# A change to a kernel

A Trainium2 kernel in raw Bass. Each change is traced through the code before it is run; then its result is given, and at the end why.

## The inputs

The reference program's inputs, by name, type and shape:

~~~text
x: float32 [3125, 256]
src: int32 [50000]
dst: int32 [50000]
edge_type_64: int32 [50000]
L0_gnn_fc1_w: float32 [256, 256]
L0_gnn_attn_l1: float32 [8, 32]
L0_gnn_attn_r1: float32 [8, 32]
L0_gnn_bias1: float32 [256]
L0_gnn_fc2_w: float32 [256, 256]
L0_gnn_attn_l2: float32 [1, 256]
L0_gnn_attn_r2: float32 [1, 256]
L0_gnn_bias2: float32 [256]
L0_gnn_wb0: float32 [256, 256]
L0_gnn_bb0: float32 [256]
L0_gnn_wb1: float32 [256, 512]
L0_gnn_bb1: float32 [256]
L1_gnn_query_emb: float32 [256]
L1_gnn_Wq: float32 [256, 256]
L1_gnn_bq: float32 [256]
L1_gnn_Wk: float32 [256, 256]
L1_gnn_bk: float32 [256]
L1_gnn_Wv: float32 [256, 256]
L1_gnn_bv: float32 [256]
L1_gnn_rel_w: float32 [64, 64]
L1_gnn_Wo: float32 [256, 256]
L1_gnn_bo: float32 [256]
L1_gnn_gamma: float32 [256]
L1_gnn_beta: float32 [256]
~~~

## The kernel

This version passes the check below. Parts that the changes do not touch are left out, as marked.

~~~python
import numpy as np
import concourse.bass as bass
from concourse import mybir
# ... lines 4 to 9 stand in the diff
P = 128
N, E, D, R = 3125, 50000, 256, 64
BLOCKS = -(-N // P)
NP = BLOCKS * P
TILES = -(-E // P)
TCH = -(-TILES // P)
GROUP = 8
SLOTS = 4
STEP = GROUP * SLOTS
ITEMS = -(-(TILES + BLOCKS - 1) // STEP) * STEP
GROUPS = ITEMS // GROUP
TURNS = ITEMS // STEP
ICH = -(-ITEMS // P)
LAST = ITEMS - (ICH - 1) * P
H1, H2, H3 = 8, 1, 4
UB = 5
PIECE = 23
ROW = 16
BTURNS = BLOCKS // UB
BIG = 1.0e30
PAD_DST = NP - 1
DEG = D + H1
AW = DEG + 1
EPS = 1e-5
class Count:
    def __init__(self, sem):
        self.sem, self.n, self.turn, self.per, self.at = sem, 0, None, 0, 0
    def enter(self, turn, per):
        self.turn, self.per, self.at = turn, per, self.n
    def leave(self, turns):
        assert self.n - self.at == self.per, (self.n - self.at, self.per)
        self.n = self.at + self.per * turns
        self.turn = None
    def add(self, k=1):
        self.n += k
    def value(self):
        return self.n if self.turn is None else self.turn * self.per + self.n
def graph_layers(nc, a, out):
    ctx = ExitStack()
    with ctx:
        def sb(name, shape, dt=F32):
            return ctx.enter_context(nc.sbuf_tensor(name, shape, dt))
        def sem(name):
            return ctx.enter_context(nc.semaphore(name))
        def dram(name, shape, dt=F32):
            return nc.dram_tensor(name, shape, dt).ap()
        tab_feat1 = dram("tab_feat1", (NP, D))
        tab_feat2 = dram("tab_feat2", (NP, D))
        tab_k = dram("tab_k", (NP, D))
# ... lines 59 to 71 stand in the diff
        src_hi = sb("src_hi", [P, ITEMS])
        block_dst = sb("block_dst", [P, ITEMS])
        block_i = sb("block_i", [P, ITEMS], I32)
        el = sb("el", [P, BLOCKS * H1])
        er = sb("er", [P, BLOCKS, H1])
# ... lines 77 to 83 stand in the diff
        rows = sb("rows", [P, SLOTS, GROUP, D])
        index_slot = sb("index_slot", [P, SLOTS, GROUP], I32)
        w_a = sb("w_a", [P, 2, 3 * D])
        w_b = sb("w_b", [P, 2, D])
        w_el = sb("w_el", [P, 2, 2, H1])
        bias_row = sb("bias_row", [1, 3 * D])
# ... lines 90 to 98 stand in the diff
            for n in sizes:
                got.append(arena[:, at:at + n])
                at += n
            assert at <= ARENA
            return got
        ps = ctx.enter_context(nc.psum_tensor("ps", [P, 8, 512], F32))
        v = views(3 * TCH * P, 3 * TCH * P, TCH * ITEMS, TCH * ITEMS, ITEMS, 4 * ITEMS, 4 * TCH * P, 12 * TCH)
        tiles_i = v[0].bitcast(I32).rearrange("p (a c e) -> p a c e", a=3, c=TCH)
        tiles_f = v[1].rearrange("p (a c e) -> p a c e", a=3, c=TCH)
        sel = v[2].rearrange("p (c i) -> p c i", c=TCH)
# ... lines 109 to 115 stand in the diff
        falls = v[2].rearrange("p (c e) -> p c e", c=TCH)
        sort_cols = v[3].bitcast(I32).rearrange("p (k t) -> p k t", k=4)
        sort_dst, sort_level, sort_rank = (v[4][:, k * TILES:(k + 1) * TILES] for k in range(3))
        sort_less = v[5].rearrange("p (t e) -> p t e", e=P)
        sort_row_i = v[6][:, 0:2 * P].bitcast(I32).rearrange("p (s e) -> p s e", s=2)
        sort_row, sort_same = v[6][:, 2 * P:3 * P], v[6][:, 3 * P:4 * P]
        sort_back = v[7].bitcast(I32)
# ... lines 123 to 137 stand in the diff
        h_t = v[2].rearrange("p (j k n) -> p j k n", j=UB, k=2)
        stage = v[3].rearrange("p (j a d) -> p j a d", j=UB, a=2)
        h_n = v[4].rearrange("p (j d) -> p j d", j=UB)
        tmp_n = v[5].rearrange("p (j d) -> p j d", j=UB)
# ... lines 142 to 148 left out
        order_flag = sb("order_flag", [1, 1], I32)
# ... lines 150 to 159 left out
        rows_stored = sem("item_rows_stored")
# ... lines 161 to 167 left out
        node_dve = sem("node_products_read_dve")
# ... lines 169 to 171 left out
        gathered = [sem(f"rows_gathered{s}") for s in range(SLOTS)]
        slot_claimed = sem("rows_slot_claimed")
        stats_made = sem("row_statistics_made")
        slot_used = [sem(f"rows_used{s}") for s in range(SLOTS)]
        bcast_in = [sem(f"item_rows_broadcast{s}") for s in range(2)]
        onehot_made = [sem(f"onehot_made{s}") for s in range(2)]
        score_mm = [sem(f"score_products_made{s}") for s in range(2)]
        score_read = [sem(f"score_products_read{s}") for s in range(2)]
        pair_mm = sem("pair_products_made")
# ... lines 181 to 194 left out
        def begin(eng, name, others):
            k = STAGES.index(name)
            for o in others:
                if k:
                    eng.wait_ge(phase[o], k)
# ... lines 200 to 202 left out
        def nth(u, s):
            return u * (SLOTS // 2) + s // 2
        HALF = GROUPS // 2
        @block.sync
        def _(sp):
            def end():
                sp.sem_inc(phase["sp"], 1)
            sp.wait_ge(consts, 1)
            full, tail = E // P, E % P
            for k, name in enumerate(["src", "dst", "edge_type_64"]):
                v = a[name]
                w = v[0:(TCH - 1) * P * P].rearrange("(c p e) -> p c e", c=TCH - 1, e=P)
                sp.dma_start(tiles_i[:, k, 0:TCH - 1, :], w).then_inc(edges_in, 16)
                m = full - (TCH - 1) * P
                w = v[(TCH - 1) * P * P:full * P].rearrange("(p e) -> p e", e=P)
                sp.dma_start(tiles_i[0:m, k, TCH - 1, :], w).then_inc(edges_in, 16)
                w = v[full * P:E].rearrange("(p e) -> p e", p=1)
                sp.dma_start(tiles_i[m:m + 1, k, TCH - 1, 0:tail], w).then_inc(edges_in, 16)
            after = a["dst"][1:E]
            m = full - (TCH - 1) * P
            w = after[0:(TCH - 1) * P * P].rearrange("(c p e) -> p c e", c=TCH - 1, e=P)
            sp.dma_start(next_i[:, 0:TCH - 1, :], w).then_inc(edges_in, 16)
            w = after[(TCH - 1) * P * P:full * P].rearrange("(p e) -> p e", e=P)
            sp.dma_start(next_i[0:m, TCH - 1, :], w).then_inc(edges_in, 16)
            w = after[full * P:E - 1].rearrange("(p e) -> p e", p=1)
            sp.dma_start(next_i[m:m + 1, TCH - 1, 0:tail - 1], w).then_inc(edges_in, 16)
            sp.wait_ge(order_known, 1)
            unsorted = sp.value_load(order_flag[0:1, 0:1], min_val=0, max_val=1)
            with sp.If(unsorted != 0):
                sp.wait_ge(sort_done, 1)
                with nc.allow_non_contiguous_dma(reason="only for edges out of order"):
                    for k, name in enumerate(["src", "dst", "edge_type_64"]):
# ... lines 235 to 238 left out
                with nc.sync.Fori(0, full // 2) as t:
                    for k in range(2):
                        sp.wait_ge(sort_row_used[k], t)
                        row = a["dst"][bass.ds(t * (2 * P) + k * P, P)]
                        sp.dma_start(sort_row_i[:, k], row.partition_broadcast(P)).then_inc(sort_row_in[k], 16)
                sp.wait_ge(sort_done, 2)
                row = a["dst"][full * P:E]
                sp.dma_start(sort_row_i[:, 0, 0:tail], row.partition_broadcast(P)).then_inc(sort_row_in[0], 16)
                sp.wait_ge(sort_done, 3)
                for c in range(TCH):
# ... lines 249 to 252 left out
                sp.wait_ge(sort_back_used, TCH)
            sp.dma_start(w_a[:, :, 0:D], halves(a["fc1_t"])).then_inc(weights_in[0], 16)
            sp.dma_start(w_a[:, :, D:2 * D], halves(a["wb0_t"])).then_inc(weights_in[0], 16)
            sp.dma_start(bias_row[:, D:2 * D], a["bb0"]).then_inc(weights_in[0], 16)
# ... lines 257 to 265 stand in the diff
                def turn(t, b0):
                    for j in range(UB):
                        if loads:
                            sp.wait_ge(node_mm, t + turns_before)
                            sp.wait_ge(node_dve, t + turns_before)
                            loads(j, b0 + j)
                    if stores:
                        sp.wait_ge(node_act, t + (turns_before + 1))
                        for j in range(UB):
                            stores(j, b0 + j)
                with nc.sync.Fori(0, BTURNS) as t:
                    turn(t, t * UB)
            begin(sp, "node1", ["dve", "pe", "act"])
            for k, name in enumerate(["attn_l1", "attn_r1"]):
                sp.dma_start(attn[:, k, :], a[name].broadcast_to([P, D])).then_inc(weights_in[0], 16)
            def load_xt(j, b):
                sp.dma_start(x_t[:, j], x_t_d[:, :, bass.ds(b * P, P)]).then_inc(x_loaded[j], 16)
            def load_x(j, b):
                sp.dma_start(x_n[:, j], a["x"][bass.ds(b * P, P), :]).then_inc(x_loaded[j], 16)
            def load_v(j, b):
                sp.dma_start(stage[:, j, 1], tab_v[bass.ds(b * P, P), :]).then_inc(x_loaded[j], 16)
            def store(table, part):
                def go(j, b):
                    sp.dma_start(table[bass.ds(b * P, P), :], stage[:, j, part]).then_inc(node_stored[j], 16)
# ... lines 290 to 298 left out
            end()
            def score_rows(layer, name, first):
                begin(sp, name, ["dve", "pe", "act"])
                flat = [rows_d[x].rearrange("i e -> (i e)") for x in (first, "block_dst")]
                with nc.sync.Fori(0, TURNS) as u:
                    for s in range(SLOTS):
                        sp.wait_ge(onehot_made[s % 2], nth(u, s) + layer * HALF)
                        for k in range(2):
                            row = flat[k][bass.ds(u * (STEP * P) + s * GROUP * P, GROUP * P)]
                            sp.dma_start(bcast[:, s % 2, k], row.partition_broadcast(P)).then_inc(bcast_in[s % 2], 16)
                end()
            def seg_rows(name, heads, chunks):
# ... lines 311 to 313 left out
                for h in range(heads):
                    sp.dma_start(seg[0][h * chunks:(h + 1) * chunks, 0:n], row).then_inc(seg_in, 16)
# ... lines 316 to 321 left out
            sp.dma_start(w_a[:, :, 0:D], halves(a["fc2_t"])).then_inc(weights_in[1], 16)
            sp.dma_start(w_a[:, :, D:2 * D], halves(a["wb1_t"][D:2 * D, :])).then_inc(weights_in[1], 16)
# ... lines 324 to 336 left out
            for k, name in enumerate(["wq", "wk", "wv"]):
                sp.dma_start(w_a[:, :, k * D:(k + 1) * D], halves(a[name])).then_inc(weights_in[2], 16)
# ... lines 339 to 342 left out
            sp.dma_start(rel_sb[:], a["rel"]).then_inc(weights_in[2], 16)
# ... lines 344 to 350 left out
            begin(sp, "final", ["dve", "pe", "act"])
# ... lines 352 to 355 left out
            def final_turn(t, b0, last):
                for j in range(UB):
                    sp.wait_ge(node_dve, t + 3 * BTURNS)
                    load_v(j, b0 + j)
                sp.wait_ge(node_dve, t + (3 * BTURNS + 1))
                for j in range(UB):
                    m = N - (BLOCKS - 1) * P if last and j == UB - 1 else P
                    sp.dma_start(out[bass.ds((b0 + j) * P, m), :], h_n[0:m, j]).then_inc(node_stored[j], 16)
            with nc.sync.Fori(0, BTURNS - 1) as t:
# ... lines 365 to 368 left out
        def _(pool):
            step = Count(pool_step)
            def did(ins):
                ins.then_inc(pool_step, 1)
                step.add()
                pool.wait_ge(pool_step, step.value())
            did(nc.gpsimd.memset(tiles_i[:, :, TCH - 1, :], 0))
            did(nc.gpsimd.memset(tiles_i[:, 1, TCH - 1, :], PAD_DST))
            did(nc.gpsimd.memset(next_i[:, TCH - 1, :], PAD_DST))
            pool.sem_inc(consts, 1)
            nc.gpsimd.memset(ones[:], 1.0)
            nc.gpsimd.memset(eps_col[:], EPS)
            did(nc.gpsimd.memset(ident[:], 0.0))
            nc.gpsimd.affine_select(out=ident[:], in_=ident[:], compare_op=ALU.not_equal, fill=1.0, base=0,
                                    pattern=[[1, P]], channel_multiplier=-1)
            nc.gpsimd.affine_select(out=below[:], in_=ones[:], compare_op=ALU.is_gt, fill=0.0, base=0,
                                    pattern=[[1, P]], channel_multiplier=-1)
            nc.gpsimd.affine_select(out=before_edge[:], in_=ones[:], compare_op=ALU.is_gt, fill=0.0, base=0,
# ... lines 387 to 393 stand in the diff
            pool.sem_inc(consts, 1)
            pool.wait_ge(order_known, 1)
            unsorted = pool.value_load(order_flag[0:1, 0:1], min_val=0, max_val=1)
            with pool.If(unsorted != 0):
# ... lines 398 to 400 left out
                with nc.gpsimd.Fori(0, TILES) as t:
                    pool.wait_ge(sort_scattered, t * 16)
                    nc.gpsimd.tensor_copy(sort_record[:, 0:4], sort_cols[:, :, bass.ds(t, 1)]).then_inc(sort_copied, 1)
                    pool.wait_ge(sort_copied, t + 2)
                    pool.sem_inc(sort_ready, 1)
                    nc.gpsimd.indirect_dma_start(
                        sorted_d, bass.IndirectOffsetOnAxis(ap=sort_record[:, 3:4], axis=0), sort_record, None,
# ... lines 408 to 410 left out
            def gathers(nth_pass, table, name):
                k = STAGES.index(name)
                pool.wait_ge(phase["sp"], k + 1)
                with nc.gpsimd.Fori(0, TURNS) as u:
                    step.enter(u, SLOTS)
                    for s in range(SLOTS):
                        pool.wait_ge(gathered[s], (u + nth_pass * TURNS) * (16 * GROUP))
                        did(nc.gpsimd.tensor_copy(index_slot[:, s], src_i[:, bass.ds(u * STEP + s * GROUP, GROUP)]))
                        pool.wait_ge(slot_used[s], u + nth_pass * TURNS)
                        pool.sem_inc(slot_claimed, 1)
                        for g in range(GROUP):
                            nc.gpsimd.indirect_dma_start(
                                rows[:, s, g, :], None, table,
                                bass.IndirectOffsetOnAxis(ap=index_slot[:, s, g:g + 1], axis=0),
                            ).then_inc(gathered[s], 16)
                    step.leave(TURNS)
# ... lines 427 to 431 left out
        def _(pe):
            def end():
                pe.sem_inc(phase["pe"], 1)
            pe.wait_ge(consts, 2)
            pe.wait_ge(order_dve, 1)
            nc.tensor.matmul(ps[0:1, 7, 0:1], order_col[:, 0:1], ones[:, 0:1], start=True, stop=True).then_inc(order_pe, 1)
            pe.wait_ge(edge_dve, 1)
            nc.tensor.matmul(ps[:, 0, 0:TCH], below[:], tile_s[:, 4, :], start=True, stop=True)
            nc.tensor.matmul(ps[:, 1, 0:TCH], ones[:], tile_s[:, 4, :], start=True, stop=True).then_inc(edge_pe, 1)
# ... lines 441 to 448 left out
            for k in range(4):
                w = item_f[:, k, :] if k != 1 else block_dst[:]
                for c in range(ICH):
                    m = P if c < ICH - 1 else LAST
# ... lines 453 to 455 left out
            end()
            begin(pe, "node1", ["dve", "act"])
            pe.wait_ge(weights_in[0], 5 * 16)
            pe.wait_ge(edge_dve, 5)
            with nc.tensor.Fori(0, BTURNS) as t:
                for j in range(UB):
                    pe.wait_ge(x_loaded[j], (t + 1) * 16)
                    if j == 0:
                        pe.wait_ge(node_dve, t)
                        pe.wait_ge(node_act, t)
                    for k in range(2):
                        nc.tensor.matmul(ps[:, j, :], x_t[:, j, k, :], w_a[:, k, 0:2 * D], start=k == 0, stop=False)
                    nc.tensor.matmul(ps[:, j, D:2 * D], ones[0:1, :], bias_row[:, D:2 * D], start=False, stop=True)
# ... lines 469 to 473 left out
            end()
            regs = [pe.alloc_register(f"pe_block{g}") for g in range(GROUP)]
            def blocks(u, s):
                pe.load(regs, block_i[0:1, bass.ds(u * STEP + s * GROUP, GROUP)])
                return [pe.snap(r, min_val=0, max_val=BLOCKS - 1) for r in regs]
            def gat_scores(layer, name, heads):
                begin(pe, name, ["dve", "act", "sp"])
                w = BLOCKS * heads
                with nc.tensor.Fori(0, TURNS) as u:
                    for s in range(SLOTS):
                        bs = blocks(u, s)
                        pe.wait_ge(onehot_made[s % 2], nth(u, s) + (layer * HALF + 1))
                        pe.wait_ge(score_read[s % 2], nth(u, s) + layer * HALF)
# ... lines 487 to 497 stand in the diff
                end()
            def pair_scores(layer, name):
                begin(pe, name, ["dve", "act", "sp"])
                with nc.tensor.Fori(0, TURNS) as u:
                    for s in range(SLOTS):
                        bs = blocks(u, s)
                        pe.wait_ge(onehot_made[s % 2], nth(u, s) + (layer * HALF + 1))
# ... lines 505 to 515 stand in the diff
                begin(pe, name, ["dve", "act"])
                each = ITEMS // chunks
                m = heads * chunks
                for j in range(each):
# ... lines 520 to 528 left out
                for k in range(2):
                    last = nc.tensor.matmul(ps[0:m, 1, k:k + 1], chunk_row[:, 8 + k, 0:m], ones[0:1, 0:1],
# ... lines 531 to 533 left out
                for j in range(each):
                    last = nc.tensor.transpose(ps[:, j // 4, j % 4 * m:(j % 4 + 1) * m],
                                               seg[1][0:m, j * P:(j + 1) * P], ident[0:m, 0:m])
                last.then_inc(seg_back, 1)
                pe.wait_ge(seg_back, n + 1)
                end()
            def sums(n, name, heads, width):
                begin(pe, name, ["dve", "act"])
                with nc.tensor.Fori(0, TURNS) as u:
                    for s in range(SLOTS):
                        pe.wait_ge(weighted_made, u * SLOTS + (s + 1 + n * GROUPS))
# ... lines 545 to 549 left out
                end()
            def transposes(turn):
                pe.wait_ge(h_made, turn + 1)
# ... lines 553 to 564 left out
            with nc.tensor.Fori(0, BTURNS) as t:
                pe.wait_ge(node_dve, t + BTURNS)
# ... lines 567 to 587 left out
            with nc.tensor.Fori(0, BTURNS) as t:
                pe.wait_ge(node_dve, t + 2 * BTURNS)
# ... lines 590 to 606 left out
            with nc.tensor.Fori(0, BTURNS) as t:
                transposes(t + 2 * BTURNS)
                pe.wait_ge(ht_copied, t + (2 * BTURNS + 1))
                pe.wait_ge(node_dve, t + 3 * BTURNS)
                for j in range(UB):
                    for k in range(2):
                        nc.tensor.matmul(ps[:, j, 0:D], h_t[:, j, k, :], w_b[:, k, :], start=k == 0, stop=False)
                    last = nc.tensor.matmul(ps[:, j, 0:D], ones[0:1, :], bias_row[:, 0:D], start=False, stop=True)
                last.then_inc(node_mm, 1)
        @block.scalar
        def _(act):
            step = Count(act_step)
            def did(ins):
                ins.then_inc(act_step, 1)
                step.add()
                act.wait_ge(act_step, step.value())
            def end():
                act.sem_inc(phase["act"], 1)
            def idle(name):
                begin(act, name, ["act"])
                end()
            idle("items")
            def copy_transposes(t, before, bias=None):
                act.wait_ge(t_made, t + (before + 1))
                for bank in range(3):
                    n = 2 if bank < 2 else 1
                    src = ps[:, 5 + bank, 0:2 * n * P].rearrange("p (j k n) -> p j k n", k=2, n=P)
                    dst = h_t[:, 2 * bank:2 * bank + n]
                    if bias is None:
                        last = nc.scalar.copy(dst, src)
                    else:
                        for k in range(2):
                            last = nc.scalar.activation(dst[:, :, k], src[:, :, k], ACT.Identity, bias=bias[:, k:k + 1])
# ... lines 640 to 644 left out
            def gat_copies(t, before, heads):
                products(t, before, 1, before)
                nc.scalar.copy(stage[:, :, 0, :], ps[:, 0:UB, 0:D])
                terms = ps[:, 7, 256:256 + 16 * UB].rearrange("p (j a h) -> p j a h", j=UB, a=2)
# ... lines 649 to 668 stand in the diff
                act.wait_ge(seg_t, n + 1)
                for bank in range(-(-each // 4)):
                    k = min(4, each - 4 * bank) * P
                    last = nc.scalar.copy(seg[1][0:m, 4 * bank * P:4 * bank * P + k], ps[0:m, bank, 0:k])
                last.then_inc(seg_copied, 1)
                act.wait_ge(seg_dve, 3 * n + 3)
                nc.scalar.activation(seg[1][0:m, 0:each * P], seg[1][0:m, 0:each * P], ACT.Exp).then_inc(seg_exp, 1)
                act.wait_ge(seg_back, n + 1)
                view = scores[:, 0:ITEMS * heads].rearrange("p (m j) -> p j m", j=each)
                for bank in range(-(-each // 4)):
                    k = min(4, each - 4 * bank)
                    last = nc.scalar.copy(view[:, 4 * bank:4 * bank + k],
                                          ps[:, bank, 0:k * m].rearrange("p (j m) -> p j m", j=k))
                did(last)
                end()
            def deviations(k):
                act.wait_ge(variance, k)
                nc.scalar.activation(small[:, :, 8:9], small[:, :, 7:8], ACT.Sqrt, bias=eps_col[:]).then_inc(deviation, 1)
            begin(act, "node1", ["dve", "pe"])
            with nc.scalar.Fori(0, BTURNS) as t:
# ... lines 689 to 695 stand in the diff
            with nc.scalar.Fori(0, BTURNS) as t:
                copy_transposes(t, 0)
# ... lines 698 to 704 stand in the diff
            act.wait_ge(weights_in[2], 9 * 16)
            did(nc.scalar.mul(query_col[:], query_col[:], 0.1))
            did(nc.scalar.mul(rel_sb[:], rel_sb[:], 0.2))
            with nc.scalar.Fori(0, BTURNS) as t:
# ... lines 709 to 712 left out
                for bank in range(3):
                    n = 2 if bank < 2 else 1
                    last = nc.scalar.copy(stage[:, 2 * bank:2 * bank + n, 1, :],
                                          ps[:, 5 + bank, 0:n * D].rearrange("p (j d) -> p j d", j=n))
# ... lines 717 to 723 stand in the diff
            with nc.scalar.Fori(0, BTURNS) as t:
                copy_transposes(t, 2 * BTURNS)
                deviations(t * 2 + (BTURNS + 1))
                deviations(t * 2 + (BTURNS + 2))
        @block.vector
        def _(dve):
            step = Count(dve_step)
            vec = nc.vector
            def did(ins):
                ins.then_inc(dve_step, 1)
                step.add()
                dve.wait_ge(dve_step, step.value())
            def end():
                dve.sem_inc(phase["dve"], 1)
            def signal(sem):
                dve.sem_inc(sem, 1)
            def sort_edges():
                inner = Count(sort_step)
                def then(ins):
                    ins.then_inc(sort_step, 1)
                    inner.add()
                    dve.wait_ge(sort_step, inner.value())
# ... lines 746 to 749 left out
                signal(sort_done)
# ... lines 751 to 753 left out
                def rank_tile(t, k):
                    then(vec.tensor_copy(sort_row, sort_row_i[:, k]))
                    signal(sort_row_used[k])
                    level = sort_level[:, bass.ds(t, 1)]
                    then(vec.tensor_scalar(level, level, -0.5, None, ALU.add))
                    then(vec.tensor_tensor(sort_same, sort_row, sort_dst[:, bass.ds(t, 1)].broadcast_to([P, P]),
# ... lines 760 to 806 left out
            did(vec.tensor_tensor(many, hi, lo, ALU.subtract))
            did(vec.tensor_scalar(many, many, 1.0, None, ALU.add))
            did(vec.scalar_tensor_tensor(many, tile_no[:], float(TILES), many, ALU.is_lt, ALU.mult))
            signal(edge_dve)
            dve.wait_ge(edge_pe, 1)
            did(vec.memset(total[:, 0:1], 0.0))
            for c in range(1, TCH):
                did(vec.tensor_tensor(total[:, c:c + 1], total[:, c - 1:c], ps[:, 1, c - 1:c], ALU.add))
            did(vec.tensor_tensor(start, total, ps[:, 0, 0:TCH], ALU.add))
            did(vec.tensor_tensor(stop, start, many, ALU.add))
            did(vec.tensor_tensor(shift, lo, start, ALU.subtract))
            for c in range(TCH):
                did(vec.tensor_scalar(item_tmp, iota_free[:], start[:, c:c + 1], None, ALU.is_ge))
                did(vec.scalar_tensor_tensor(sel[:, c, :], iota_free[:], stop[:, c:c + 1], item_tmp,
                                             ALU.is_lt, ALU.mult))
                did(vec.scalar_tensor_tensor(bsel[:, c, :], iota_free[:], shift[:, c:c + 1], sel[:, c, :],
                                             ALU.add, ALU.mult))
            signal(edge_dve)
# ... lines 825 to 830 left out
            did(vec.scalar_tensor_tensor(block_dst[:], ps[:, 3, 0:ITEMS], -float(P), item_f[:, 0, :],
                                         ALU.mult, ALU.add))
            did(vec.tensor_tensor(block_dst[:], block_dst[:], ps[:, 4, 0:ITEMS], ALU.add))
            did(vec.tensor_scalar(block_dst[:], block_dst[:], -1.0, None, ALU.add))
            did(vec.tensor_scalar(tmp_i, src_i[:], 7, None, ALU.arith_shift_right))
            did(vec.tensor_copy(src_hi[:], tmp_i))
            did(vec.tensor_scalar(tmp_i, src_i[:], P - 1, None, ALU.bitwise_and))
            did(vec.tensor_copy(item_f[:, 2, :], tmp_i))
# ... lines 839 to 847 stand in the diff
                dve.wait_ge(weights_in[k], 16 * count)
                for side in range(2):
                    did(vec.tensor_tensor(tmp_n[:, 0:2, :], w_a[:, :, 0:D],
                                          attn[:, side:side + 1, :].broadcast_to([P, 2, D]), ALU.mult))
                    did(vec.tensor_reduce(w_el[:, :, side, 0:heads],
                                          tmp_n[:, 0:2, :].rearrange("p k (h d) -> p k h d", h=heads), AX.X, ALU.add))
                signal(edge_dve)
            begin(dve, "node1", ["pe", "act", "sp"])
            attention_columns(0, 5, H1)
            did(vec.memset(acc[:], 0.0))
            with vec.Fori(0, BTURNS) as t:
                dve.wait_ge(node_act, t + 1)
# ... lines 860 to 873 stand in the diff
                            src_hi[:, bass.ds(first, GROUP)].unsqueeze(2).broadcast_to([P, GROUP, BLOCKS]), ALU.is_equal))
                        dve.wait_ge(score_mm[z], nth(u, s) + (layer * HALF + 1))
                        for q in range(GROUP // 2):
                            got = ps[:, z * 4 + q, 0:2 * (w + heads)].rearrange("p (i x) -> p i x", i=2)
                            last = vec.tensor_tensor(
                                product[:, z, 2 * q:2 * q + 2, 0:w].rearrange("p i (h b) -> p i h b", h=heads),
                                got[:, :, 0:w].rearrange("p i (b h) -> p i h b", h=heads),
                                hot[:, 2 * q:2 * q + 2, :].unsqueeze(2).broadcast_to([P, 2, heads, BLOCKS]), ALU.mult)
                            did(last)
                        source = product[:, z, :, w:w + heads]
                        did(vec.tensor_reduce(source, product[:, z, :, 0:w].rearrange("p i (h b) -> p i h b", h=heads),
                                              AX.X, ALU.add))
                        four = ps[:, z * 4:z * 4 + 4, 0:2 * (w + heads)].rearrange("p q (i x) -> p q i x", i=2)
                        pairs = source.rearrange("p (q i) h -> p q i h", i=2)
# ... lines 888 to 903 stand in the diff
                            key = product[:, z, g, 0:D].rearrange("p (h d) -> p h d", h=H3)
                            did(vec.tensor_tensor(key, rows[:, s, g, :].rearrange("p (h d) -> p h d", h=H3),
                                                  ps[:, g, D:D + R].unsqueeze(1).broadcast_to([P, H3, R]), ALU.add))
                            vec.tensor_tensor(product[:, z, g, 0:D], product[:, z, g, 0:D],
# ... lines 908 to 918 stand in the diff
                each, m = ITEMS // chunks, heads * chunks
                L = each * P
                dst, score, gap, top = (b[0:m] for b in seg)
# ... lines 922 to 924 left out
                did(vec.tensor_tensor(gap[:, 1:L], dst[:, 1:L], dst[:, 0:L - 1], ALU.not_equal))
                did(vec.tensor_scalar(gap[:, 1:L], gap[:, 1:L], -BIG, None, ALU.mult))
# ... lines 927 to 930 left out
                for k, end_v in enumerate([top[:, 0:1], top[:, L - 1:L], dst[:, 0:1], dst[:, L - 1:L]]):
                    did(vec.tensor_copy(chunk_col[0:m, k:k + 1], end_v))
                signal(seg_dve)
                dve.wait_ge(seg_small, 2 * n + 1)
                did(vec.tensor_copy(chunk_row[:, 0:4, 0:m], ps[0:1, 0, :].rearrange("p (k c) -> p k c", k=4)[:, :, 0:m]))
                head_top, tail_top, head_dst, tail_dst, whole, joint, a0, b0, before, after, a1, b1 = (
                    chunk_row[:, k, 0:m] for k in range(12))
                did(vec.tensor_tensor(whole, head_dst, tail_dst, ALU.not_equal))
                did(vec.tensor_scalar(whole, whole, -BIG, None, ALU.mult))
                did(vec.tensor_tensor(joint[:, 1:m], head_dst[:, 1:m], tail_dst[:, 0:m - 1], ALU.not_equal))
                did(vec.tensor_scalar(joint[:, 1:m], joint[:, 1:m], -BIG, None, ALU.mult))
# ... lines 942 to 950 left out
                signal(seg_dve)
# ... lines 952 to 962 left out
            def sums(n, name, heads, width, nth_pass):
# ... lines 964 to 966 left out
                def build(u, s, peeled=False):
                    z = s % 2
                    first = u * STEP + s * GROUP
                    dve.wait_ge(gathered[s], (u + (nth_pass * TURNS + 1)) * (16 * GROUP))
# ... lines 971 to 977 left out
                    vec.tensor_tensor(weighted[:, z, :, 0:D].rearrange("p i (h d) -> p i h d", h=heads),
                                      rows[:, s].rearrange("p i (h d) -> p i h d", h=heads),
                                      share.unsqueeze(3).broadcast_to([P, GROUP, heads, D // heads]),
                                      ALU.mult).then_inc(weighted_made, 1)
                def add(u, s):
                    dve.load(regs, block_i[0:1, bass.ds(u * STEP + s * GROUP, GROUP)])
                    bs = [dve.snap(r, min_val=0, max_val=BLOCKS - 1) for r in regs]
                    dve.wait_ge(weighted_made, u * SLOTS + (s + 1 + n * GROUPS))
# ... lines 986 to 1003 left out
            def turn_of(buf, t):
                return buf[:, bass.ds(t * UB, UB), :]
# ... lines 1006 to 1019 left out
            def norm(k):
# ... lines 1021 to 1023 left out
                signal(stats_made)
# ... lines 1025 to 1029 left out
                for j in range(UB):
                    last = vec.tensor_scalar(h_n[:, j], h_n[:, j], small[:, j, 6:7], small[:, j, 9:10],
                                             ALU.subtract, ALU.mult)
                did(last)
            NORM = 3
            gat_scores(0, "score1", H1)
            soft(0, "soft1", H1, P // H1, 0)
            sums(0, "sum1", H1, AW, 0)
            begin(dve, "node2", ["pe", "act"])
            attention_columns(1, 7, H2)
            did(vec.tensor_copy(deg[:].unsqueeze(2), acc[:, :, DEG:AW]))
            with vec.Fori(0, BTURNS) as t:
                step.enter(t, 9)
                mean_rows(t, H1)
                add_residual(t)
                did(vec.tensor_scalar(h_n, h_n, 0.0, None, ALU.max))
                signal(h_made)
                dve.wait_ge(node_act, t + (BTURNS + 1))
                vec.tensor_scalar(turn_of(base, t), ps[:, 0:UB, D:2 * D], 1.0, None, ALU.mult).then_inc(node_dve, 1)
                step.leave(BTURNS)
            dve.wait_ge(node_dve, 2 * BTURNS)
            did(vec.memset(acc[:], 0.0))
            end()
            gat_scores(1, "score2", H2)
            soft(1, "soft2", H2, ITEMS // 4, H1)
            sums(1, "sum2", H2, D + H2, 1)
# ... lines 1056 to 1062 stand in the diff
                    dve.wait_ge(x_loaded[j], (t + (2 * BTURNS + 1)) * 16)
                did(vec.tensor_tensor(h_n, h_n, x_n, ALU.add))
                norm(t + 1)
# ... lines 1066 to 1073 stand in the diff
            end()
            pair_scores(2, "score3")
            soft(2, "soft3", H3, P // H3, H1 + H2)
            sums(2, "sum3", H3, D + H3, 3)
            begin(dve, "final", ["pe", "act"])
            dve.wait_ge(weights_in[3], 4 * 16)
            with vec.Fori(0, BTURNS) as t:
                step.enter(t, 6 + 1 + 2 * NORM + 3)
# ... lines 1082 to 1084 left out
                did(vec.tensor_scalar(small[:, :, 10:11], deg[:, bass.ds(t * UB, UB)].unsqueeze(2), 0.5, None, ALU.is_lt))
                for j in range(UB):
                    dve.wait_ge(x_loaded[j], (t + (3 * BTURNS + 1)) * 16)
                did(vec.tensor_tensor(tmp_n, stage[:, :, 1, :], small[:, :, 10:11].broadcast_to([P, UB, D]), ALU.mult))
                did(vec.tensor_tensor(h_n, h_n, tmp_n, ALU.add))
                signal(h_made)
                dve.wait_ge(node_mm, t + (3 * BTURNS + 1))
                did(vec.tensor_tensor(h_n, ps[:, 0:UB, 0:D], turn_of(base, t), ALU.add))
                norm(t * 2 + (BTURNS + 1))
                did(vec.tensor_tensor(h_n, h_n, bias_all[:, 0:1, :].broadcast_to([P, UB, D]), ALU.mult))
                did(vec.tensor_tensor(h_n, h_n, bias_all[:, 1:2, :].broadcast_to([P, UB, D]), ALU.add))
                did(vec.tensor_tensor(h_n, h_n, turn_of(base, t), ALU.add))
                norm(t * 2 + (BTURNS + 2))
                signal(node_dve)
                step.leave(BTURNS)
def kernel(**inputs):
# ... lines 1101 to 1107 left out
    for k in ("src", "dst", "edge_type_64"):
# ... lines 1109 to 1126 left out
~~~

## The check

Each version is built for the chip and then run in the instruction-level simulator with its race detector on. The run must end, and the outputs must be finite and agree with the reference within bounds. A version can fail by a data race, a semaphore race, a deadlock, NaN or inf, wrong values, a read of memory that it has not written, or a refusal by the build. The simulator fills memory that was never written with NaN and refuses most reads of bytes that still belong to an earlier tile.

## Change 1, to the kernel above

~~~diff
--- before.py
+++ after.py
@@ -4,6 +4,8 @@
 from contextlib import ExitStack
 F32 = mybir.dt.float32
 I32 = mybir.dt.int32
+I16 = mybir.dt.int16
+BF16 = mybir.dt.bfloat16
 ALU = mybir.AluOpType
 ACT = mybir.ActivationFunctionType
 AX = mybir.AxisListType
@@ -59,13 +61,13 @@
         tab_v = dram("tab_v", (NP, D))
         row_names = ["dst", "block_dst", "src_low", "type"]
         sorted_d = dram("sorted_edges", (TILES * P, ROW), I32)
-        rows_d = {k: dram("rows_" + k, (ITEMS, P)) for k in row_names}
+        rows_d = {k: dram("rows_" + k, (ITEMS, P), I16 if k == "dst" else BF16) for k in row_names}
         ident = sb("ident", [P, P])
         below = sb("below", [P, P])
         before_edge = sb("before_edge", [P, P])
         ones = sb("ones", [P, P])
         iota_free = sb("iota_free", [P, ITEMS])
-        neg_part = sb("neg_part", [P, 1])
+        part_no = sb("part_no", [P, 1])
         tile_no = sb("tile_no", [P, TCH])
         eps_col = sb("eps_col", [P, 1])
         src_i = sb("src_i", [P, ITEMS], I32)
@@ -77,7 +79,10 @@
         deg = sb("deg", [P, BLOCKS])
         acc = sb("acc", [P, BLOCKS, AW])
         base = sb("base", [P, BLOCKS, D])
-        queries = sb("queries", [P, BLOCKS, D])
+        el_parts = sb("el_parts", [P, 3, BLOCKS * H1], BF16)
+        er_parts = sb("er_parts", [P, 3, BLOCKS, H1], BF16)
+        rel_parts = sb("rel_parts", [R, 3, R], BF16)
+        query_parts = sb("query_parts", [P, 3, BLOCKS, D], BF16)
         scores = sb("scores", [P, ITEMS * H1])
         def by_item(heads):
             return scores[:, 0:ITEMS * heads].rearrange("p (h i) -> p i h", h=heads)
@@ -90,9 +95,9 @@
         bias_all = sb("bias_all", [P, 2, D])
         rel_sb = sb("rel_sb", [R, R])
         query_col = sb("query_col", [P, 2])
-        chunk_row = sb("chunk_row", [1, 12, P])
+        chunk_row = w_a[0:1].rearrange("p k n -> p (k n)").rearrange("p (r c) -> p r c", r=12)
         chunk_col = sb("chunk_col", [P, 4])
-        ARENA = 13900
+        ARENA = 10900
         arena = sb("arena", [P, ARENA])
         def views(*sizes):
             got, at = [], 0
@@ -109,7 +114,8 @@
         bsel = v[3].rearrange("p (c i) -> p c i", c=TCH)
         item_tmp = v[4]
         item_f = v[5].rearrange("p (a i) -> p a i", a=4)
-        rows_t = v[6].rearrange("p (a c e) -> p a c e", a=4, c=TCH)
+        rows_t = [v[6][:, k * TCH * P // 2:(k + 1) * TCH * P // 2].bitcast(I16 if k == 0 else BF16).rearrange(
+            "p (c e) -> p c e", c=TCH) for k in range(4)]
         tile_s = v[7].rearrange("p (k c) -> p k c", k=12)
         v = views(3 * TCH * P, TCH * P, TCH * P, 4 * TILES, 3 * TILES, PIECE * P, 4 * P, ROW * P, ROW, 4 + PIECE)
         next_i = v[1].bitcast(I32).rearrange("p (c e) -> p c e", c=TCH)
@@ -123,15 +129,17 @@
         sort_record = v[8].bitcast(I32)
         order_col = v[9][:, 0:4]
         sort_dst_sum = v[9][:, 4:4 + PIECE]
-        v = views(4 * GROUP * P, 4 * GROUP * P, 2 * GROUP * 32, 2 * GROUP * AW)
-        bcast = v[0].rearrange("p (s a e) -> p s a e", s=2, a=2)
-        onehot_t = v[1].rearrange("p (s a e) -> p s a e", s=2, a=2)
+        v = views(2 * GROUP * P, 2 * GROUP * P, 2 * GROUP * 32, 2 * GROUP * AW)
+        bcast = v[0].bitcast(BF16).rearrange("p (s a e) -> p s a e", s=2, a=2)
+        onehot_t = v[1].bitcast(BF16).rearrange("p (s a e) -> p s a e", s=2, a=2)
         hi_onehot = v[2].rearrange("p (s g d) -> p s g d", s=2, g=GROUP)
         product = v[3].rearrange("p (s g d) -> p s g d", s=2, g=GROUP)
         v = views(2 * GROUP * P, 2 * GROUP * AW)
         onehot = v[0].rearrange("p (s g d) -> p s g d", s=2, g=GROUP)
         weighted = v[1].rearrange("p (s g d) -> p s g d", s=2, g=GROUP)
-        seg = views(*[ITEMS * H1 + 8] * 4)
+        SEG = ITEMS * H1
+        v = views(SEG // 2, SEG, SEG // 2 + 8, SEG)
+        seg = [v[0].bitcast(I16), v[1], v[2].bitcast(BF16), v[3]]
         v = views(UB * 2 * P, UB * D, UB * 2 * P, UB * 2 * D, UB * D, UB * D, UB * 40, 2 * D)
         x_t = v[0].rearrange("p (j k n) -> p j k n", j=UB, k=2)
         x_n = v[1].rearrange("p (j d) -> p j d", j=UB)
@@ -257,9 +265,9 @@
             sp.wait_ge(edge_dve, 4)
             for k, name in enumerate(row_names):
                 w = rows_d[name][0:(ICH - 1) * P, :].rearrange("(c p) e -> p c e", p=P)
-                sp.dma_start(w, rows_t[:, k, 0:ICH - 1, :]).then_inc(rows_stored, 16)
+                sp.dma_start(w, rows_t[k][:, 0:ICH - 1, :]).then_inc(rows_stored, 16)
                 sp.dma_start(rows_d[name][(ICH - 1) * P:ITEMS, :],
-                             rows_t[0:LAST, k, ICH - 1, :]).then_inc(rows_stored, 16)
+                             rows_t[k][0:LAST, ICH - 1, :]).then_inc(rows_stored, 16)
             sp.wait_ge(rows_stored, 2 * 4 * 16)
             end()
             def node(name, turns_before, loads, stores, last_rows=None):
@@ -387,7 +395,7 @@
                                     pattern=[[-1, P]], channel_multiplier=1)
             nc.gpsimd.iota(iota_free[:], [[1, ITEMS]], base=0, channel_multiplier=0,
                            allow_small_or_imprecise_dtypes=True)
-            nc.gpsimd.iota(neg_part[:], [[0, 1]], base=0, channel_multiplier=-1,
+            nc.gpsimd.iota(part_no[:], [[0, 1]], base=0, channel_multiplier=1,
                            allow_small_or_imprecise_dtypes=True)
             did(nc.gpsimd.iota(tile_no[:], [[P, TCH]], base=0, channel_multiplier=1,
                                allow_small_or_imprecise_dtypes=True))
@@ -487,11 +495,13 @@
                         for g in range(GROUP):
                             bank, at = s % 2 * 4 + g // 2, g % 2 * (w + heads)
                             e = slice(g * P, (g + 1) * P)
-                            nc.tensor.matmul(ps[:, bank, at:at + w], onehot_t[:, s % 2, 0, e], el[:, 0:w],
-                                             start=True, stop=True)
-                            last = nc.tensor.matmul(ps[:, bank, at + w:at + w + heads], onehot_t[:, s % 2, 1, e],
-                                                    er[:, bass.ds(bs[g], 1), 0:heads].rearrange("p a h -> p (a h)"),
-                                                    start=True, stop=True)
+                            for k in range(3):
+                                nc.tensor.matmul(ps[:, bank, at:at + w], onehot_t[:, s % 2, 0, e],
+                                                 el_parts[:, k, 0:w], start=k == 0, stop=k == 2)
+                            for k in range(3):
+                                part = er_parts[:, k, bass.ds(bs[g], 1), 0:heads].rearrange("p a h -> p (a h)")
+                                last = nc.tensor.matmul(ps[:, bank, at + w:at + w + heads],
+                                                        onehot_t[:, s % 2, 1, e], part, start=k == 0, stop=k == 2)
                         last.then_inc(score_mm[s % 2], 1)
                 for s in range(2):
                     pe.wait_ge(score_mm[s], (layer + 1) * HALF)
@@ -505,11 +515,14 @@
                         for g in range(GROUP):
                             pe.wait_ge(pair_read, u * STEP + (s * GROUP + g + 1))
                             e = slice(g * P, (g + 1) * P)
-                            nc.tensor.matmul(ps[:, g, 0:D], onehot_t[:, s % 2, 1, e],
-                                             queries[:, bass.ds(bs[g], 1), :].rearrange("p a d -> p (a d)"),
-                                             start=True, stop=True)
-                            nc.tensor.matmul(ps[:, g, D:D + R], onehot_t[0:R, s % 2, 0, e], rel_sb[:],
-                                             start=True, stop=True).then_inc(pair_mm, 1)
+                            for k in range(3):
+                                part = query_parts[:, k, bass.ds(bs[g], 1), :].rearrange("p a d -> p (a d)")
+                                nc.tensor.matmul(ps[:, g, 0:D], onehot_t[:, s % 2, 1, e], part,
+                                                 start=k == 0, stop=k == 2)
+                            for k in range(3):
+                                last = nc.tensor.matmul(ps[:, g, D:D + R], onehot_t[0:R, s % 2, 0, e],
+                                                        rel_parts[:, k, :], start=k == 0, stop=k == 2)
+                            last.then_inc(pair_mm, 1)
                 pe.wait_ge(pair_mm, ITEMS)
                 end()
             def soft(n, name, heads, chunks):
@@ -649,20 +662,6 @@
                 el_v = el[:, 0:BLOCKS * heads].rearrange("p (b h) -> p b h", h=heads)
                 nc.scalar.copy(el_v[:, bass.ds(t * UB, UB), :], terms[:, :, 0, 0:heads])
                 nc.scalar.copy(er[:, bass.ds(t * UB, UB), 0:heads], terms[:, :, 1, 0:heads]).then_inc(node_act, 1)
-            def onehots(layer, name):
-                begin(act, name, ["dve", "pe"])
-                with nc.scalar.Fori(0, TURNS) as u:
-                    step.enter(u, SLOTS)
-                    for s in range(SLOTS):
-                        act.wait_ge(bcast_in[s % 2], nth(u, s) * 32 + 32 * (layer * HALF + 1))
-                        did(nc.scalar.activation(bcast[:, s % 2], bcast[:, s % 2], ACT.Abs, bias=neg_part[:]))
-                        act.wait_ge(score_mm[s % 2], nth(u, s) + layer * HALF)
-                        nc.scalar.activation(onehot_t[:, s % 2], bcast[:, s % 2], ACT.Relu, bias=ones[:, 0:1],
-                                             scale=-1.0).then_inc(onehot_made[s % 2], 1)
-                    step.leave(TURNS)
-                for s in range(2):
-                    act.wait_ge(onehot_made[s], (layer + 1) * HALF)
-                end()
             def soft(n, name, heads, chunks):
                 begin(act, name, ["dve", "pe"])
                 each, m = ITEMS // chunks, heads * chunks
@@ -689,7 +688,7 @@
                 gat_copies(t, 0, H1)
             act.wait_ge(node_act, BTURNS)
             end()
-            onehots(0, "score1")
+            idle("score1")
             soft(0, "soft1", H1, P // H1)
             idle("sum1")
             begin(act, "node2", ["dve", "pe"])
@@ -698,7 +697,7 @@
                 gat_copies(t, BTURNS, H2)
             act.wait_ge(node_act, 2 * BTURNS)
             end()
-            onehots(1, "score2")
+            idle("score2")
             soft(1, "soft2", H2, ITEMS // 4)
             idle("sum2")
             begin(act, "node3", ["dve", "pe"])
@@ -717,7 +716,7 @@
                 last.then_inc(node_act, 1)
             act.wait_ge(node_act, 3 * BTURNS)
             end()
-            onehots(2, "score3")
+            idle("score3")
             soft(2, "soft3", H3, P // H3)
             idle("sum3")
             begin(act, "final", ["dve", "pe"])
@@ -839,9 +838,9 @@
             signal(edge_dve)
             dve.wait_ge(edge_pe, 3)
             for k in range(4):
-                did(vec.tensor_copy(rows_t[:, k, 0:ICH - 1, :],
+                did(vec.tensor_copy(rows_t[k][:, 0:ICH - 1, :],
                                     ps[:, k, 0:(ICH - 1) * P].rearrange("p (c e) -> p c e", e=P)))
-                did(vec.tensor_copy(rows_t[0:LAST, k, ICH - 1, :], ps[0:LAST, k, (ICH - 1) * P:ICH * P]))
+                did(vec.tensor_copy(rows_t[k][0:LAST, ICH - 1, :], ps[0:LAST, k, (ICH - 1) * P:ICH * P]))
             signal(edge_dve)
             end()
             def attention_columns(k, count, heads):
@@ -860,14 +859,30 @@
                 vec.tensor_copy(base[:, bass.ds(t * UB, UB), :], ps[:, 0:UB, D:2 * D]).then_inc(node_dve, 1)
             dve.wait_ge(node_dve, BTURNS)
             end()
+            def split(parts, value, rest, factor=1.0):
+                did(vec.tensor_scalar(rest, value, factor, None, ALU.mult))
+                for k in range(3):
+                    did(vec.tensor_scalar(parts[k], rest, 1.0, None, ALU.mult))
+                    if k < 2:
+                        did(vec.tensor_tensor(rest, rest, parts[k], ALU.subtract))
+            def onehots(layer, u, s, used=None):
+                z = s % 2
+                dve.wait_ge(bcast_in[z], nth(u, s) * 32 + 32 * (layer * HALF + 1))
+                vec.tensor_scalar(onehot_t[:, z], bcast[:, z], part_no[:], None,
+                                  ALU.is_equal).then_inc(onehot_made[z], 1)
             def gat_scores(layer, name, heads):
                 begin(dve, name, ["pe", "act"])
                 w = BLOCKS * heads
-                with vec.Fori(0, TURNS) as u:
-                    step.enter(u, SLOTS * 7)
+                split([el_parts[:, k, 0:w] for k in range(3)], el[:, 0:w], el[:, 0:w])
+                er_v = er[:, :, 0:heads]
+                split([er_parts[:, k, :, 0:heads] for k in range(3)], er_v, er_v)
+                onehots(layer, 0, 0)
+                def turn(u, last):
                     for s in range(SLOTS):
                         z = s % 2
                         first = u * STEP + s * GROUP
+                        if not (last and s == SLOTS - 1):
+                            onehots(layer, u + (s + 1) // SLOTS, (s + 1) % SLOTS)
                         hot = hi_onehot[:, z, :, 0:BLOCKS]
                         did(vec.tensor_tensor(
                             hot, iota_free[:, 0:BLOCKS].unsqueeze(1).broadcast_to([P, GROUP, BLOCKS]),
@@ -888,16 +903,23 @@
                         did(vec.tensor_tensor(pairs, pairs, four[:, :, :, w:w + heads], ALU.add))
                         signal(score_read[z])
                         vec.scalar_tensor_tensor(by_item(heads)[:, bass.ds(first, GROUP), :], source, 0.2, source, ALU.mult, ALU.max)
-                    step.leave(TURNS)
+                with vec.Fori(0, TURNS - 1) as u:
+                    step.enter(u, SLOTS * 7)
+                    turn(u, False)
+                    step.leave(TURNS - 1)
+                turn(TURNS - 1, True)
                 did(vec.memset(chunk_col[:, 0:1], 0.0))
                 end()
             def pair_scores(layer, name):
                 begin(dve, name, ["pe", "act"])
+                split([rel_parts[:, k] for k in range(3)], rel_sb[:], rel_sb[:])
                 dve.sem_inc(pair_read, GROUP)
-                with vec.Fori(0, TURNS) as u:
-                    step.enter(u, SLOTS * (GROUP + 1))
+                onehots(layer, 0, 0)
+                def turn(u, last):
                     for s in range(SLOTS):
                         z = s % 2
+                        if not (last and s == SLOTS - 1):
+                            onehots(layer, u + (s + 1) // SLOTS, (s + 1) % SLOTS)
                         dve.wait_ge(gathered[s], (u + (2 * TURNS + 1)) * (16 * GROUP))
                         for g in range(GROUP):
                             dve.wait_ge(pair_mm, u * STEP + (s * GROUP + g + 1))
@@ -908,11 +930,14 @@
                                               ps[:, g, 0:D], ALU.mult).then_inc(pair_read, 1)
                         dve.wait_ge(pair_read, u * STEP + (s + 2) * GROUP)
                         signal(slot_used[s])
-                        signal(score_mm[z])
                         did(vec.tensor_reduce(by_item(H3)[:, bass.ds(u * STEP + s * GROUP, GROUP), :],
                                               product[:, z, :, 0:D].rearrange("p i (h d) -> p i h d", h=H3),
                                               AX.X, ALU.add))
-                    step.leave(TURNS)
+                with vec.Fori(0, TURNS - 1) as u:
+                    step.enter(u, SLOTS * (GROUP + 1))
+                    turn(u, False)
+                    step.leave(TURNS - 1)
+                turn(TURNS - 1, True)
                 end()
             def soft(n, name, heads, chunks, rows_before):
                 begin(dve, name, ["pe", "act"])
@@ -1056,7 +1081,7 @@
             begin(dve, "node3", ["pe", "act"])
             dve.wait_ge(weights_in[2], 9 * 16)
             with vec.Fori(0, BTURNS) as t:
-                step.enter(t, 8 + 1 + NORM + 1)
+                step.enter(t, 8 + 1 + NORM + 1 + 6)
                 mean_rows(t, H2)
                 add_residual(t)
                 for j in range(UB):
@@ -1066,8 +1091,9 @@
                 did(vec.tensor_scalar(turn_of(base, t), h_n, 1.0, None, ALU.mult))
                 signal(h_made)
                 dve.wait_ge(node_act, t + (2 * BTURNS + 1))
-                vec.tensor_scalar(turn_of(queries, t), ps[:, 0:UB, 0:D], float(R) ** -0.5, None,
-                                  ALU.mult).then_inc(node_dve, 1)
+                split([query_parts[:, k, bass.ds(t * UB, UB), :] for k in range(3)],
+                      ps[:, 0:UB, 0:D], tmp_n, float(R) ** -0.5)
+                signal(node_dve)
                 step.leave(BTURNS)
             dve.wait_ge(node_dve, 3 * BTURNS)
             did(vec.memset(acc[:], 0.0))
~~~

### Trace

1. Hunks in order.
 - Imports: I16 and BF16.
 - `rows_d`: 2-byte DRAM, int16 for dst, bf16 otherwise. `neg_part` becomes `part_no`.
 - `queries` goes; `el_parts`, `er_parts`, `rel_parts`, `query_parts` (bf16, three parts) arrive.
 - `chunk_row` becomes a view of `w_a[0:1]`; ARENA goes from 13900 to 10900.
 - `rows_t` is a list of four 2-byte views; `bcast` and `onehot_t` are bf16; `seg` is int16, fp32, bf16, fp32.
 - SP stores `rows_t[k]`; the Pool iota makes 0..127.
 - PE: three accumulating matmuls per product in banks 0-7; `pair_mm` moves to the last one.
 - ACT: `onehots` removed, three `idle` calls added.
 - DVE: copies into `rows_t`; `split`, `onehots`, prefetch and peeled turns; `signal(score_mm[z])` removed; node3 split with 6 more steps.

2. Constants: BLOCKS 25, TILES 391, TCH 4, ITEMS 416, GROUPS 52, TURNS 13, HALF 26, ICH 4, LAST 32. Does each arena view set fit 10900 words?
 - Items: 1536+1536+1664+1664+416+1664+2048+48 = 10576.
 - Sort: 1536+512+512+1564+1173+2944+512+2048+16+27 = 10844.
 - Scores: 2048+2048+512+4240 = 8848. Sums: 2048+4240 = 6288.
 - Soft: 1664+3328+1672+3328 = 9992. Node: 1280+1280+1280+2560+1280+1280+200+512 = 9672.
 All pass the assert. SBUF per partition: +1200+1200+384+38400 against -25600-6144-12000, a net of -2560 bytes.

3. Shapes of the narrow views. `rows_t[k]` takes 256 words, so 512 two-byte elements = 4×128. `bcast` has 4096 elements = 2×2×1024. `seg[0]` has 3328 elements; the soft lengths L are 26·128 = 3328, 4·128 = 512 and 13·128 = 1664. `chunk_row` is 2·768 = 1536 = 12·128. All agree. Only `gap` keeps 8 spare words; the scans that might use column L are left out.

4. Are the values exact? dst reaches at most 3199, inside int16. src_low and type stay under 128. `block_dst` can lie far outside 0..127 for an edge of another block. bf16 holds integers exactly to 256, and larger magnitudes round to values still outside 0..127, so `is_equal` against `part_no` gives no false hit. The one-hot is exactly 0 or 1. `gap` holds 0 or about -1e30, where rounding keeps the role. The fp32 `block_dst` in SBUF is untouched.

5. `split`: rest = value·factor, part0 = bf16(rest), rest -= part0, part1, rest -= part1, part2. Three 8-bit significands cover fp32's 24 bits. The did count is 1+3+2 = 6. Every step waits, so the same-engine read after write that the Trainium skill's VectorE page warns about is covered. The in-place `el` split follows `begin(dve, name, ["pe","act"])`, and ACT waits on `node_act` before its end. `rel_sb` was scaled under `did` in ACT's node3.

6. Who writes the parts before PE reads them? DVE finishes both splits, then issues `onehots(layer, 0, 0)`, whose completion increments `onehot_made[0]`. PE waits `nth(u, s) + (layer * HALF + 1)`, so for layer 0 it waits 1. Its reads of `el_parts` and `er_parts` follow. `rel_parts` is ordered the same way. `query_parts` is finished in node3, before phase dve rises. With heads = 1, `er_parts[:, k, :, 0:1]` writes exactly the columns PE reads.

7. PSUM groups. In a gat bank, region `at:at+w` runs start, middle, stop before `at+w` starts, then the odd g does the same. The Trainium skill's PSUM page says a start clears the bits of the whole bank but not the data. Each earlier group is already complete, so nothing needed is lost. The width is 2·208 = 416 of 512. Pair scores use D then R in one bank, also sequentially. Both operands are bf16 in SBUF. PE completes matmuls in order, so an increment on the last covers the earlier ones.

8. One-hot prefetch by hand, layer 0.
 - Before the loop: item 0 waits `bcast_in[0]` ≥ 32, writes z=0.
 - u=0, s=0: item 1 waits `bcast_in[1]` ≥ 32, writes z=1, then DVE waits `score_mm[0]` ≥ 1.
 - s=1: the next z=0 one-hot waits `bcast_in[0]` ≥ 64. Does PE still read z=0? DVE passed `score_mm[0]` ≥ 1 one slot earlier.
 - s=3: u+1, slot 0, nth = 2, wait 96. Middle, u=6, s=3: nth(7,0) = 14, wait 480, and `score_mm[0]` ≥ 14 was seen at s=2.
 - Last: turn(12, True) makes slots 1, 2, 3 and skips the next. Total 52, 26 per z.
 SP overwrites `bcast[z]` only after `onehot_made[z]` ≥ nth, which rises when DVE's read completes. The two increments of 16 per round are waited as a full 32, and the next pair is issued only after that. Layer 1 starts at 32·27 = 864, consistent with 26 rounds done.

9. Can the prefetch deadlock? For slot s+1 SP needs the one-hot of slot s-1, already made. PE for slot s needs its one-hot, already issued, and `score_read` of two slots back. DVE needs only DMAs and then PE. No cycle.

10. Pair scores: the one-hot for s+1 reuses the buffer of s-1, whose eight items DVE awaited through `pair_mm`, and that increment sits on the last rel matmul. At s=0, g=7 PE needs `pair_read` ≥ 8, given by `sem_inc(pair_read, GROUP)`. The dropped `signal(score_mm[z])` fed ACT's removed wait; the printed waits on `score_mm` end at 2·HALF, all supplied by PE.

11. Counts. gat: 1+4+1+1 = 7 per slot. Pair: 8+1 = 9. `enter`/`leave` cover 12 turns, and the peeled turn counts by plain n. Splits before `enter` move `at` alike. node3: the old product had no did, so +6 is exact; `signal(node_dve)` follows completed reads of PSUM.

12. New arena overlap: `hi_onehot` (4096:4608) and `product` (4608:8848) now overlap `stage` (3840:6400), which SP's stores read, yet DVE's begin names only pe and act. Is that a race? Every such write follows `onehots(layer, 0, 0)`, which waits `bcast_in`. SP issues that broadcast only after finishing its node stage; the wait on the stores there is left out, though gathers rely on the same phase count. The splits before it write outside the arena. Closed by the `bcast_in` wait.

13. ACT `idle` raises its phase early, but one engine raises it in order and soft begins with dve and pe. ACT's node copies are waited before its end. The printed waits on `onehot_made`, which the removed block fed, now depend on DVE's `onehots`.

14. `chunk_row` on `w_a`: soft1 writes row 0 after PE left node1. SP reloads `w_a` for weights_in[1] after left-out lines. If those lines include the sum1 begin on dve, pe and act, soft1 is finished and the load is ordered; if the load were issued straight after the segment rows, it would race. The printed lines do not decide this. The last load into `w_a` printed is for weights_in[2], so soft3 is harmless.

15. Weighing: counts, buffer reuse, exactness and space all close. The riskiest visible access is DVE's write into former `stage` bytes, closed by `dve.wait_ge(bcast_in[z], ...)`. The remaining doubt is the `w_a` reload in unseen lines, with hidden scan columns second. No printed line leads to a failure, so a pass is expected.

Verdict before the run: it passes the check (chance of passing: 80 in 100).

### Result

The version deadlocked.

~~~text
DeadlockException: Deadlock detected!
simulate(): machine quiescent with 6 timeline(s) still parked — deadlock:
  Core 0: DVE waits for PE, PE waits for DVE.
  The program has branches, so an instruction said to be still to come may never run.
  Core 0: DVE is stuck at I-6085 (TensorTensor, kernel.py:893): score_products_made0 (Sem164) is 2 and must be >= 3. PE I-1708 (Matmult, kernel.py:503) adds 1 on each pass of its loop, and PE is stuck in that loop at I-1516; 3 more instructions would add to it.
  Core 0: PE is stuck at I-1516 (EventSemaphore, just before kernel.py:499): onehot_made0 (Sem162) is 2 and must be >= 3. DVE I-6118 (TensorScalarPtr, kernel.py:871) adds 1 on each pass of its loop, and DVE is stuck in that loop at I-6085; 8 more instructions would add to it.
  Core 0: PL is stuck at I-759 (EventSemaphore, just before kernel.py:430): rows_used0 (Sem156) is 0 and must be >= 1. DVE I-6452 (EventSemaphore, just after kernel.py:1008) would add 1, but comes 179 instructions after I-6085, where DVE is stuck; 7 more instructions would add to it.
  Core 0: SP is stuck at I-10609 (FusedRegOps, just before kernel.py:316): onehot_made0 (Sem162) is 2 and must be >= 3. DVE I-6118 (TensorScalarPtr, kernel.py:871) adds 1 on each pass of its loop, and DVE is stuck in that loop at I-6085; 8 more instructions would add to it.
  ... the rest is left out
~~~

## Trying a fix

DVE waits for `score_mm[0]` ≥ 3, which is `nth(1, 0) + 1`, and PE for `onehot_made[0]` ≥ 3. By then three one-hots with z=0 should exist: the one before the loop, the one for slot 2 and the one for turn 1, slot 0. The semaphore is 2, so the third was never emitted. In `gat_scores`, change 1 names a parameter of `turn` `last`, but the body keeps `last = vec.tensor_tensor(`. From slot 0 on, `last` is an instruction, hence true, and at `s == SLOTS - 1` the test skips `onehots` even with False passed. Step 8 assumed that call. A repair must keep the flag intact; renaming the product's local does so and keeps the prefetch. `turn` in `pair_scores` and SP's `final_turn` rebind nothing in their printed lines. The message's rest is cut.

~~~diff
--- before.py
+++ after.py
@@ -891,9 +891,9 @@
                         for q in range(GROUP // 2):
                             got = ps[:, z * 4 + q, 0:2 * (w + heads)].rearrange("p (i x) -> p i x", i=2)
-                            last = vec.tensor_tensor(
+                            masked = vec.tensor_tensor(
                                 product[:, z, 2 * q:2 * q + 2, 0:w].rearrange("p i (h b) -> p i h b", h=heads),
                                 got[:, :, 0:w].rearrange("p i (b h) -> p i h b", h=heads),
                                 hot[:, 2 * q:2 * q + 2, :].unsqueeze(2).broadcast_to([P, 2, heads, BLOCKS]), ALU.mult)
-                            did(last)
+                            did(masked)
                         source = product[:, z, :, w:w + heads]
                         did(vec.tensor_reduce(source, product[:, z, :, 0:w].rearrange("p i (h b) -> p i h b", h=heads),
~~~

With the flag intact, slot 3 of every looped turn makes the next turn's first one-hot, so z=0 gets 1 + 12·2 + 1 = 26 per layer, which is `HALF`. The `did` count stays 7 per slot and no space changes. Both layers of `gat_scores` are mended by the one edit. The remaining risk lies in what the deadlock hid: the reload of `w_a` under `chunk_row`, ordered by left-out lines, and the narrow `seg` views. A pass is likely. Chance of passing: 85 in 100.

The patched version passed the check.

The pass confirms that the flag reaches the test at slot 3 intact, and with it all the prefetched one-hots of both `gat_scores` layers. The patch cures the fault and gives up nothing of change 1: it only renames a local, adds no wait and keeps every `did`. The printed lines show no other place to mend. The pass does not show which left-out line orders the `w_a` reload, and the patched version was not run on a chip.

## Why change 1 failed

The rule is Python name binding, read from the code: an assignment inside a function replaces the value that the parameter received, for every later test in that call. The loop body is traced once, so every pass of the loop lacks what the trace skipped.

Before the change, the same assignment was harmless. DVE's loop tested no flag, and ACT's own `onehots` loop made one one-hot per slot without a condition.

A chip would hang as well (not run): the increment is absent from the program, and the Trainium skill's page on debugging hangs lists unsatisfiable semaphore waits as a cause.

The trace in hindsight. Step 8 went wrong. It ran the prefetch with `last` as False at u=6, s=3 and counted "Total 52, 26 per z". It never followed the name through the body, where the unchanged line `last = vec.tensor_tensor(`, printed in the kernel listing but in no hunk of change 1, runs between the test at s=0 and the test at s=3. With the rebinding, z=0 would get 1+13 = 14 one-hots even if nothing blocked, against 26 for z=1. Step 9's "No cycle" rested on two false premises: that the one-hot for PE's slot was "already issued", and that the one-hot of slot s-1, which SP needs, was "already made". Both fail for turn 1, slot 0, where the message shows PE and SP waiting for `onehot_made0` to reach 3. Step 15 carried this on: its "No printed line leads to a failure" is false, since the rebinding line is printed.

Step 10 holds on the printed lines: the DVE `pair_scores` body does not rebind `last` there. Step 11's 7 per slot is right, and the patched version keeps it, but `step` does not count one-hots, so it could not expose the missing one. Step 14's doubt about the `w_a` reload was not what the failing run reported. The patched version changes nothing there and passed the check.

To carry over. When a loop body becomes a Python function with a parameter that the body tests, search the whole body, the unchanged lines between the hunks included, for an assignment to that name. Then evaluate the condition again for each unrolled trip after the assignment.
